# A change to a kernel

A Trainium2 kernel in raw Bass. Each change is traced through the code before it is run; then its result is given, and at the end why.

## The inputs

From the reference program:

~~~python
kernel_name = 'mk_conv_preact_d4_conv_nchw2048_r2_3e54d6'
~~~

The reference program's inputs, by name, type and shape:

~~~text
x: float32 [4, 1024, 32, 32]
L0_conv_cfc_w: float32 [1024, 3]
L0_conv_bn_w: float32 [1024]
L0_conv_bn_b: float32 [1024]
L1_conv_cfc_w: float32 [1024, 3]
L1_conv_bn_w: float32 [1024]
L1_conv_bn_b: float32 [1024]
L2_conv_cfc_w: float32 [1024, 3]
L2_conv_bn_w: float32 [1024]
L2_conv_bn_b: float32 [1024]
L3_conv_conv_w: float32 [1024, 1024, 1, 9]
L3_conv_conv_b: float32 [1024]
L3_conv_prelu_a: float32 []
~~~

## The kernel

This version passes the check below. Parts that the changes do not touch are left out, as marked.

~~~python
import concourse.bass as bass
from concourse import mybir
from contextlib import ExitStack
import itertools
def gated_norm_and_column_scan_kernel(nc, x_cols, w_t, gate_params, conv_bias, prelu_slope, out_cols):
    fp32 = mybir.dt.float32
    fp32r = mybir.dt.float32r
    bf16 = mybir.dt.bfloat16
    fp16 = mybir.dt.float16
    i32 = mybir.dt.int32
    ALU = mybir.AluOpType
    ACT = mybir.ActivationFunctionType
    AX = mybir.AxisListType
    P, CT, COLS, NH = x_cols.shape
    N = 4
    H = NH // N
    C = CT * P
    PIX = H * COLS
    LAYERS = gate_params.shape[1]
    GROUP = C // 32
    NSTAT = 3
    MEDIAN_RANK = C * NSTAT // 2 - 1
    GN_EPS = 1e-5
    FIRST_PULL, FIRST_SPAN = 0.703952253, 2.38924456
    THIRD = 0.375
    BN_DIV = 1.0 / (1.0 + 1e-5) ** 0.5
    HALF = C // 2
    STEPS = 2 * (COLS - 1)
    SEARCH_LO, SEARCH_WIDTH = -149 / 256, 2.0
    MARKS = 8
    SHARES = P // (N * MARKS)
    ROUNDS = 8
    STEP = [SEARCH_WIDTH / MARKS ** (k + 1) for k in range(ROUNDS)]
    MARKED = N * MARKS
    TERMS = MARKED + 2
    VALUES = NSTAT * CT
    EACH = VALUES // SHARES // 2 * P
    COUNT_LIMIT = 2 * MEDIAN_RANK + 0.5 - SHARES * EACH
    BIG = 1e30
    COPY_COL = COLS - 4
    WARM_UPS = 16
    ctx = ExitStack()
    with ctx:
        def sb(name, shape, dt=fp32):
            return ctx.enter_context(nc.sbuf_tensor(name, shape, dt))
        def pb(name, shape, dt=fp32):
            return ctx.enter_context(nc.psum_tensor(name, shape, dt))
        def sem(name):
            return ctx.enter_context(nc.semaphore(name))
        x_sb = sb("x_sb", [P, CT, COLS, NH])
        pairing = ExitStack()
        pairs = pairing.enter_context(nc.sbuf_tensor("pairs", [P, 4 * C + P], fp32))
        pairing.close()
        w_hi = sb("w_hi", [P, CT, C], fp32r)
        landing = ExitStack()
        w_raw = landing.enter_context(nc.sbuf_tensor("w_raw", [P, CT, C], fp32))
# ... lines 57 to 59 left out
        ident = sb("ident", [P, P])
        a_scale = sb("a_scale", [P, N, CT])
        a_shift = sb("a_shift", [P, N, CT])
        g_scale = sb("g_scale", [P, N, CT])
        g_shift = sb("g_shift", [P, N, CT])
        bias = sb("bias", [P, CT])
        neg_bias = sb("neg_bias", [P, CT])
        slope = sb("slope", [P, 1])
        neg_slope = sb("neg_slope", [P, 1])
        scratch = ExitStack()
        def tmp(name, shape, dt=fp32):
            return scratch.enter_context(nc.sbuf_tensor(name, shape, dt))
        bn_parts = tmp("bn_parts", [P, CT, N, 2, 6])
        half_max = tmp("half_max", [P, 2, N, CT])
        last_max = tmp("last_max", [P, N])
        mean_div = tmp("mean_div", [P, N, CT])
        mean_var = tmp("mean_var", [P, N, CT, 2])
        cent = tmp("cent", [P, 1 + NSTAT, N, CT])
        grown = tmp("grown", [P, 2, N, CT])
        unit = tmp("unit", [P, N, NSTAT, CT])
# ... lines 80 to 98 left out
        below = tmp("below", [P, ROUNDS], fp16)
# ... lines 100 to 116 left out
        act_buf = sb("act_buf", [P, HALF])
        both_scale = sb("both_scale", [P, N, CT])
        both_shift = sb("both_shift", [P, N, CT])
        spreading = ExitStack()
        ps_values = spreading.enter_context(nc.psum_tensor("ps_values", [P, 2 * 512], fp32))
        spreading.close()
        ps_prods = pb("ps_prods", [P, 2 * HALF])
        ps_prod = [ps_prods[:, c * HALF:(c + 1) * HALF] for c in range(2)]
        ps_turns = pb("ps_turns", [P, 2 * 512])
        ps_turn = [ps_turns[:, r * 512:(r + 1) * 512] for r in range(2)]
        ps_below = pb("ps_below", [P, 2 * 512])
        ps_group = pb("ps_group", [P, 512])
# ... lines 129 to 132 left out
        ps_second = pb("ps_second", [P, 512])
        ps_var = ps_second[:, 0:N * CT]
        ps_mid = ps_second[:, 64:64 + P]
        ps_med = ps_second[:, 256:256 + N]
        ps_lows = ps_second[:, 384:384 + N]
        ps_warm = ps_below[:, 0:512]
        x_loaded = [[sem(f"x_loaded{ct}_{b}") for b in range(2)] for ct in range(CT)]
        act_summed = sem("act_summed")
        act_shift_done = sem("act_shift_done")
        scale_ready = sem("scale_ready")
        pairs_added = sem("pairs_added")
        pairs_read = sem("pairs_read")
        means_summed = sem("means_summed")
        params_loaded = sem("params_loaded")
        folded = sem("folded")
        masks_started = sem("masks_started")
        masks_ready = sem("masks_ready")
        w_loaded = [sem(f"w_loaded{ct}") for ct in range(CT)]
        w_hi_done = sem("w_hi_done")
        w_lo_done = sem("w_lo_done")
        dve_link = sem("dve_link")
        means_asked = sem("means_asked")
# ... lines 155 to 157 left out
        consts_ready = sem("consts_ready")
# ... lines 159 to 178 left out
        product_done = sem("product_done")
        raw_copied = sem("raw_copied")
        transposed = sem("transposed")
        biased = sem("biased")
        negated = sem("negated")
        above_added = sem("above_added")
        column_added = sem("column_added")
        hi_written = sem("hi_written")
        state_ready = sem("state_ready")
        a_state_read = sem("a_state_read")
        norm_scaled = sem("norm_scaled")
        norm_ready = sem("norm_ready")
# ... lines 191 to 201 left out
        W_THIRDS = 3 * CT
        MASKS = 4
        CONSTS = 11 + 2 * (ROUNDS - 1)
        def w_third(tile, q):
            return tile[:, q // 3, q % 3 * C // 3:(q % 3 + 1) * C // 3]
        def over_rows(v, cts=CT):
            return v[:, :, :].rearrange("p n c -> p c n").unsqueeze(3).broadcast_to([P, cts, N, H])
        def column(w, ct0=0, cts=CT):
            return x_sb[:, ct0:ct0 + cts, bass.ds(w, 1), :].rearrange("p c w m -> p c (w m)")
        def by_image(col):
            return col.rearrange("p c (n h) -> p c n h", n=N)
        waste = [t[:, :].rearrange("p (w h) -> p w h", w=COLS) for t in (ps_prods, ps_turns)]
        def vector_images(ct):
            return N if ct == CT - 1 else 0
        SUMMED = range(1, CT - 1)
        ps_sums = [ps_below[:, r * 512:(r + 1) * 512] for r in range(2)]
        pair_sums = pairs[:, 0:4 * C].rearrange("p (r b w m) -> p r b w m", r=2, b=2, w=COLS // 4)
        ident_mean = pairs[:, 4 * C:4 * C + P]
        act_passes = 1 + sum((1 if ct in SUMMED else 2) * (N - vector_images(ct)) for ct in range(CT))
        def copies(k):
            pair = x_sb[:, k, COPY_COL:COPY_COL + 2, :].rearrange("p w m -> p (w m)")
            each = unit[:, :, k, :].rearrange("p n c -> p c n").unsqueeze(3).broadcast_to([P, CT, N, MARKS])
            return pair.rearrange("p (c n j) -> p c n j", n=N, j=MARKS), each
        def copied(t):
            return x_sb[:, t // 2, COPY_COL + t % 2, :]
# ... lines 227 to 231 left out
        stage_col = stage[:, :].rearrange("p (c m) -> p c m", c=CT)
        @block.sync
        def _(sp):
            for ct in range(CT):
                for b in range(2):
                    cols = slice(b * COLS // 2, (b + 1) * COLS // 2)
                    sp.dma_start(x_sb[:, ct, cols, :], x_cols[:, ct, cols, :]).then_inc(x_loaded[ct][b], 16)
            for ct in range(CT):
                sp.dma_start(w_raw[:, ct, :], w_t[:, ct, :]).then_inc(w_loaded[ct], 16)
            sp.wait_ge(spread_high, LAYERS)
            sp.dma_start(x_sb[:, :, COPY_COL:COLS, :], x_cols[:, :, COPY_COL:COLS, :]).then_inc(x_back, 16)
            sp.wait_ge(state_ready, 4)
            sp.dma_start(stage_col, x_cols[:, :, COLS - 1, :]).then_inc(x_again, 16)
            with sp.Fori(0, COLS - 2) as b:
                w = COLS - 1 - b
                sp.compute_val(w)
                sp.wait_ge(out_ready, b + 1)
                sp.dma_start(stage_col, x_cols[:, :, bass.ds(w - 1, 1), :].rearrange("p c w m -> p c (w m)"))\
                    .then_inc(x_again, 16)
                sp.dma_start(out_cols[bass.ds(w, 1)].rearrange("w p (c m) -> p c (w m)", c=CT), column(w))\
                    .then_inc(out_stored, 16)
            sp.wait_ge(out_ready, COLS - 1)
            sp.dma_start(out_cols[1].rearrange("p (c m) -> p c m", c=CT), column(1)).then_inc(out_stored, 16)
            for q in range(4):
                pair = slice(2 * q, 2 * q + 2)
                sp.wait_ge(column_added, (STEPS - 1) * 4 + q + 5)
                sp.dma_start(out_cols[0].rearrange("p (c m) -> p c m", c=CT)[:, pair, :], column(0, 2 * q, 2))\
                    .then_inc(out_stored, 16)
            sp.wait_ge(out_stored, (COLS + 3) * 16)
        @block.gpsimd
        def _(pool):
            pool.memset(ident[:, :], 0.0).then_inc(masks_started, 1)
            pool.memset(group_ones[:, :], 1.0 / GROUP).then_inc(masks_started, 1)
            pool.memset(ones_bf[:, :], 1.0).then_inc(masks_ready, 1)
            pool.memset(ones[:, :], 1.0).then_inc(masks_ready, 1)
            pool.wait_ge(masks_started, 2)
            pool.affine_select(out=ident[:, :], in_=ident[:, :], compare_op=ALU.not_equal, fill=1.0,
                               base=0, pattern=[[-1, P]], channel_multiplier=1).then_inc(masks_ready, 1)
            quads = P // GROUP
            by_group = group_ones[:, :].rearrange("p (q c) -> p q c", q=quads)
            pool.affine_select(out=by_group, in_=by_group, compare_op=ALU.is_ge, fill=0.0,
                               base=0, pattern=[[-GROUP, quads], [0, GROUP]], channel_multiplier=1)\
                .then_inc(masks_started, 1)
            pool.wait_ge(masks_started, 3)
            pool.affine_select(out=by_group, in_=by_group, compare_op=ALU.is_ge, fill=0.0,
                               base=GROUP - 1, pattern=[[GROUP, quads], [0, GROUP]], channel_multiplier=-1)\
                .then_inc(masks_ready, 1)
            pool.wait_ge(masks_ready, MASKS)
            pool.memset(eights[:, :], 1.0).then_inc(masks_started, 1)
# ... lines 281 to 320 left out
            for k in range(ROUNDS - 1):
                pool.tensor_scalar(moves[:, k, 0:MARKED].rearrange("p (n j) -> p n j", n=N),
                                   own[:, 0:N].unsqueeze(2).broadcast_to([P, N, MARKS]), STEP[k], 0.0,
                                   ALU.mult, ALU.add).then_inc(consts_ready, 1)
                pool.tensor_scalar(moves[:, k, MARKED + 1:TERMS], places[:, 0:1], STEP[k + 1] - STEP[k], 0.0,
                                   ALU.mult, ALU.add).then_inc(consts_ready, 1)
            firsts = ident[:, 0:MARKED].rearrange("p (n j) -> p n j", n=N)[:, :, 0]
            pool.tensor_scalar(ident_mean, ident[:, :], 1.0 / PIX, 0.0, ALU.mult, ALU.add).then_inc(scale_ready, 1)
            for ct in SUMMED:
                for b in range(2):
                    pool.wait_ge(x_loaded[ct][b], 16)
                    if ct - SUMMED[0] >= 2:
                        pool.wait_ge(pairs_read, 2 * (ct - SUMMED[0] - 2) + b + 1)
                    lower, upper = (slice(COLS // 4 * q, COLS // 4 * (q + 1)) for q in (2 * b, 2 * b + 1))
                    pool.tensor_tensor(pair_sums[:, ct % 2, b, :, :], x_sb[:, ct, lower, :], x_sb[:, ct, upper, :], ALU.add)\
                        .then_inc(pairs_added, 1)
            pool.wait_ge(params_loaded, 48)
            pool.tensor_scalar(neg_bias[:, :], bias[:, :], -1.0, 0.0, ALU.mult, ALU.add).then_inc(folded, 1)
            pool.tensor_scalar(neg_slope[:, :], slope[:, :], -1.0, 0.0, ALU.mult, ALU.add).then_inc(folded, 1)
            for layer in range(LAYERS):
                pool.tensor_scalar(params[:, layer, NSTAT, :], params[:, layer, NSTAT, :], BN_DIV, 0.0,
# ... lines 342 to 348 left out
            def split_low():
                for q in itertools.islice(w_thirds, 1):
                    pool.wait_ge(w_hi_done, q // 3 + 1)
                    pool.tensor_tensor(w_third(w_lo, q), w_third(w_raw, q), w_third(w_hi, q).bitcast(fp32), ALU.subtract)\
                        .then_inc(w_lo_done, 1)
# ... lines 354 to 365 left out
        def _(act):
# ... lines 367 to 372 left out
            def plane_sum(plane, func, out, **affine):
                nonlocal passes
                if passes >= 2:
                    act.wait_ge(act_summed, passes - 1)
                act.activation(waste[passes % 2][:, 0:plane.shape[1], :], plane, func,
                               accum_out=out, **affine).then_inc(act_summed, 1)
                passes += 1
            def plane_of(n, ct):
                return x_sb[:, ct, :, n * H:(n + 1) * H]
            for ct in range(CT - 1):
                for b in range(2):
                    act.wait_ge(x_loaded[ct][b], 16)
                mine = range(vector_images(ct), N)
                if ct in SUMMED:
                    act.wait_ge(means_summed, ct - SUMMED[0] + 1)
                else:
                    for n in mine:
                        plane_sum(plane_of(n, ct), ACT.Copy, mean_var[:, n, ct, 0:1], scale=1.0 / PIX)
                act.wait_ge(act_summed, passes)
                act.activation(mean_div[:, mine[0]:N, ct], mean_var[:, mine[0]:N, ct, 0], ACT.Copy,
                               scale=-PIX ** -0.5).then_inc(act_shift_done, 1)
                act.wait_ge(act_shift_done, ct + 1)
                for n in mine:
                    plane_sum(plane_of(n, ct), ACT.Square, mean_var[:, n, ct, 1:2], scale=PIX ** -0.5,
                              bias=mean_div[:, n, ct:ct + 1])
            w_tiles = iter(range(CT))
            def split_high(count):
                for ct in itertools.islice(w_tiles, count):
                    act.wait_ge(w_loaded[ct], 16)
                    act.activation(w_hi[:, ct, :], w_raw[:, ct, :], ACT.Copy).then_inc(w_hi_done, 1)
            def count_signs(layer, k):
                with nc.allow_low_precision(reason="whole numbers up to 384 are exact in float16"):
                    act.activation(act_signs, ps_halves[0], ACT.Sign, bias=moves[:, k, MARKED:MARKED + 1], scale=-1.0,
                                   accum_out=balance[:, k:k + 1]).then_inc(act_counted, 1)
            split_high(3)
            act.wait_ge(consts_ready, CONSTS)
            for layer in range(LAYERS):
                act.wait_ge(unit_ready, 2 * layer + 1)
                act.activation(*copies(1), ACT.Copy).then_inc(act_copied, 1)
                act.wait_ge(spread_low, layer + 1)
                if layer > 0:
# ... lines 414 to 424 left out
            def copy_raw(i, c, r, bank=None):
                half = slice(r * 256, r * 256 + 256)
                act.wait_ge(column_added, i * 4 + (2 * c + r + 3))
                act.activation(act_buf[:, half], ps_prod[c if bank is None else bank][:, half], ACT.Copy)                    .then_inc(raw_copied, 1)
            def biased_sides(i, c, r):
                act.wait_ge(transposed, i * 4 + (2 * c + r + 1))
                for j in range(2):
                    ct = 4 * c + 2 * r + j
                    last = act.activation(act_buf[:, (2 * r + j) * P:(2 * r + j + 1) * P],
                                          ps_turn[r][:, j * P:(j + 1) * P], ACT.Identity,
                                          bias=bias[:, ct:ct + 1])
                last.then_inc(biased, 1)
                for j in range(2):
                    ct = 4 * c + 2 * r + j
                    last = act.activation(ps_below[:, r * 512 + j * P:r * 512 + (j + 1) * P],
                                          ps_turn[r][:, j * P:(j + 1) * P], ACT.Relu,
                                          bias=neg_bias[:, ct:ct + 1], scale=-1.0)
                last.then_inc(negated, 1)
# ... lines 443 to 449 left out
            final = STEPS - 1
            act.wait_ge(product_done, final * 2 + 1)
            for r in range(2):
                copy_raw(final, 0, r)
            for r in range(2):
                biased_sides(final, 0, r)
            for r in range(2):
                act.wait_ge(product_done, final * 2 + 2 + r)
                copy_raw(final, 1, r, bank=1 - r)
                biased_sides(final, 1, r)
        @block.tensor
        def _(pe):
            pe.wait_ge(masks_ready, MASKS)
            pe.wait_ge(consts_ready, CONSTS)
            def keep_warm(count, bank):
                for _ in range(count):
                    pe.matmul(bank[:, :], ones_bf[:, :], ones_bf[:, :].unsqueeze(1).broadcast_to([P, 4, P]), start=True, stop=True)
            pe.wait_ge(x_loaded[0][1], 16)
            keep_warm(10, ps_group)
            pe.wait_ge(scale_ready, 1)
            for ct in SUMMED:
                if ct - SUMMED[0] >= 2:
                    pe.wait_ge(means_summed, ct - SUMMED[0] - 1)
                for b in range(2):
                    pe.wait_ge(pairs_added, 2 * (ct - SUMMED[0]) + b + 1)
                    for q in range(2):
                        last = pe.matmul(ps_sums[ct % 2], ident_mean, pair_sums[:, ct % 2, b, 4 * q:4 * q + 4, :],
                                         start=(b == 0 and q == 0), stop=(b == 1 and q == 1))
                    last.then_inc(pairs_read, 1)
            pe.wait_ge(act_summed, act_passes - 2)
            keep_warm(11, ps_warm)
            flat = "p n c -> p (n c)"
            for layer in range(LAYERS + 1):
                pe.wait_ge(means_asked, layer + 1)
                if layer == 0:
                    pe.matmul(ps_means, group_ones[:, :], cent[:, 1, :, :].rearrange(flat), start=True, stop=True)\
# ... lines 486 to 509 left out
                def over_lanes(counts, k):
                    return counts[:, k:k + 1].broadcast_to([P, P])
# ... lines 512 to 540 left out
            def unit_products(c, k, between=None, part=None, low=None):
                cols = slice(0, HALF) if part is None else slice(part * 256, part * 256 + 256)
                out = ps_prod[0 if part else c][:, cols]
                w_cols = slice(c * HALF + cols.start, c * HALF + cols.stop)
                pe.matmul(out, s_hi[:, k, :], w_hi[:, k, w_cols], start=(k == 0), stop=False)
                if between:
                    between()
                pe.matmul(out, s_hi[:, k, :], w_lo[:, k, w_cols], start=False, stop=False)
                if low:
                    low()
                return pe.matmul(out, s_lo[:, k, :], w_hi[:, k, w_cols],
                                 start=False, stop=(k == CT - 1))
            def turn(r, copies):
                pe.wait_ge(raw_copied, copies)
                for j in range(2):
                    q = 2 * r + j
                    last = pe.transpose(ps_turn[r][:, j * P:(j + 1) * P], act_buf[:, q * P:(q + 1) * P], ident[:, :])
                last.then_inc(transposed, 1)
            def scan_step(i):
                for k in range(4):
                    if k % 2 == 0:
                        pe.wait_ge(state_ready, i * 4 + (k // 2 + 1))
                    if k == 1:
                        unit_products(0, k, lambda: turn(0, i * 4 - 1))
                        turn(1, i * 4)
                    else:
                        unit_products(0, k)
                for k in range(2):
                    unit_products(1, k)
                for k in range(4, CT):
                    if k % 2 == 0:
                        pe.wait_ge(state_ready, i * 4 + (k // 2 + 1))
                    last = unit_products(0, k)
                last.then_inc(product_done, 1)
                unit_products(1, 2)
                unit_products(1, 3, lambda: turn(0, i * 4 + 1)).then_inc(a_state_read, 1)
                turn(1, i * 4 + 2)
                for k in range(4, CT):
                    last = unit_products(1, k)
                last.then_inc(product_done, 1)
            def first_step():
                pe.wait_ge(first_high, 1)
                unit_products(0, 0, low=lambda: pe.wait_ge(first_ready, 1))
                unit_products(1, 0)
                pe.wait_ge(state_ready, 1)
                unit_products(0, 1)
                unit_products(1, 1)
                pe.wait_ge(state_ready, 2)
                for k in range(2, 4):
                    unit_products(0, k)
                pe.wait_ge(state_ready, 3)
                for k in range(4, 6):
                    unit_products(0, k)
                pe.wait_ge(state_ready, 4)
                for k in range(6, CT):
                    last = unit_products(0, k)
                last.then_inc(product_done, 1)
                unit_products(1, 2)
                unit_products(1, 3, lambda: turn(0, 1)).then_inc(a_state_read, 1)
                turn(1, 2)
                for k in range(4, CT):
                    last = unit_products(1, k)
                last.then_inc(product_done, 1)
            def final_step(i):
# ... lines 605 to 623 left out
                for k in range(6, CT):
                    last = unit_products(1, k, part=0)
                last.then_inc(product_done, 1)
                for k in range(5):
                    unit_products(1, k, part=1)
                turn(0, i * 4 + 3)
                for k in range(5, CT):
                    last = unit_products(1, k, part=1)
                last.then_inc(product_done, 1)
                turn(1, i * 4 + 4)
            first_step()
            scan_step(1)
            with pe.Fori(2, STEPS - 2, 2) as i:
# ... lines 637 to 641 left out
        def _(dve):
            links = [0]
            def mark(ins):
                links[0] += 1
                ins.then_inc(dve_link, 1)
                return links[0]
            def after(count):
                dve.wait_ge(dve_link, count)
            def link(ins):
                after(mark(ins))
            def rsqrt_seed(out, a):
                return dve.tensor_scalar(out.bitcast(i32), a.bitcast(i32), -0.5, float(0x5F1FFFF9), ALU.mult, ALU.add)
            def rsqrt_steps(out, a, u, v):
                link(dve.scalar_tensor_tensor(v, u, -THIRD * FIRST_PULL, a, ALU.mult, ALU.mult))
                link(dve.scalar_tensor_tensor(out, v, THIRD * FIRST_PULL * FIRST_SPAN, out, ALU.add, ALU.mult))
                link(dve.tensor_tensor(u, out, out, ALU.mult))
                link(dve.scalar_tensor_tensor(v, u, -1.0 / THIRD ** 2, a, ALU.mult, ALU.mult))
                link(dve.scalar_tensor_tensor(u, v, 10.0 / 3.0, v, ALU.add, ALU.mult))
                link(dve.scalar_tensor_tensor(out, u, 5.0, out, ALU.add, ALU.mult))
            group_var, plane_var = var[:, 0, :, :], var[:, 1, :, :]
            group_rstd, plane_rstd = rstd[:, 0, :, :], rstd[:, 1, :, :]
            def plane_tops(ct, cols, out):
                return dve.tensor_reduce(out, x_sb[:, ct, cols, :].rearrange("p w (n h) -> p n w h", n=N), AX.XY, ALU.max)
            def plane_means(ct):
                first = vector_images(ct)
                dve.wait_ge(pairs_read, 2 * (ct - SUMMED[0]) + 2)
                dve.tensor_reduce(mean_var[:, first:N, ct, 0],
                                  ps_sums[ct % 2].rearrange("p (w n h) -> p n w h", w=4, n=N)[:, first:N, :, :],
                                  AX.XY, ALU.add).then_inc(means_summed, 1)
            for ct in range(CT):
                for b in range(2):
                    dve.wait_ge(x_loaded[ct][b], 16)
                    cols = slice(b * COLS // 2, (b + 1) * COLS // 2)
                    if b == 0 and ct == CT - 1:
                        plane_means(ct - 1)
                    for n in range(vector_images(ct)):
                        last = dve.bn_stats(bn_parts[:, ct, n, b, :], x_sb[:, ct, cols, n * H:(n + 1) * H])
                    if b == 1 and vector_images(ct):
                        link(last)
                        for n in range(vector_images(ct)):
                            dve.bn_aggr(mean_var[:, n, ct, :], bn_parts[:, ct, n, :, :].rearrange("p b s -> p (b s)"))
                    if b == 1 and ct == CT - 1:
                        cols = slice(COLS // 2, 7 * COLS // 8)
                    last = plane_tops(ct, cols, half_max[:, b, :, ct])
                    if b == 0 and 1 < ct < CT - 1:
                        plane_means(ct - 1)
            link(last)
            dve.wait_ge(act_summed, act_passes)
            dve.tensor_copy(cent[:, 1, :, :], mean_var[:, :, :, 0]).then_inc(means_asked, 1)
            halves = mark(dve.tensor_tensor(cent[:, 2, :, :], half_max[:, 0, :, :], half_max[:, 1, :, :], ALU.max))
            dve.tensor_scalar(plane_var, mean_var[:, :, :, 1], PIX / (PIX - 1.0), 1e-30, ALU.mult, ALU.max)
            rest = mark(plane_tops(CT - 1, slice(7 * COLS // 8, COLS), last_max[:, :]))
            after(halves)
            after(rest)
            link(dve.tensor_tensor(cent[:, 2, :, CT - 1], cent[:, 2, :, CT - 1], last_max[:, :], ALU.max))
            def layer_constants():
                dve.memset(a_scale[:, :, :], 1.0)
                dve.memset(a_shift[:, :, :], 0.0)
                dve.wait_ge(masks_ready, MASKS)
                dve.wait_ge(consts_ready, CONSTS)
                dve.wait_ge(params_loaded, 48)
                dve.wait_ge(folded, 2 * LAYERS + 2)
                added = mark(dve.tensor_tensor(fold[:, :], ident[0:2 * N, 0:N], ident[0:2 * N, N:2 * N], ALU.add))
                dve.tensor_copy(cube[:, :, NSTAT, :],
                                params[:, 0, NSTAT + 1, :].unsqueeze(1).broadcast_to([P, N, CT]))
                after(added)
                dve.tensor_scalar(fold[:, :], fold[:, :], -0.5, None, ALU.mult)
# ... lines 709 to 822 left out
            def norm_column(w, count):
                dve.tensor_tensor(by_image(column(w)), by_image(column(w)), over_rows(g_scale), ALU.mult)\
                    .then_inc(norm_scaled, 1)
                dve.wait_ge(norm_scaled, count + 1)
                dve.tensor_tensor(by_image(column(w)), by_image(column(w)), over_rows(g_shift), ALU.add)\
                    .then_inc(norm_ready, 1)
            def state_high(pair, ct0, nth):
                dve.wait_ge(column_added, nth)
                dve.tensor_scalar(s_hi[:, ct0:ct0 + 2, :], pair, 1.0, None, ALU.mult)\
                    .then_inc(hi_written, 1)
            def state_low(pair, ct0, nth):
                dve.wait_ge(hi_written, nth - 4)
                dve.tensor_tensor(s_lo[:, ct0:ct0 + 2, :], pair,
                                  s_hi[:, ct0:ct0 + 2, :].bitcast(fp32), ALU.subtract).then_inc(state_ready, 1)
            def scan_step(i, w, last=False):
                for c in range(2):
                    def add_above(r):
                        y = act_buf[:, r * 256:(r + 1) * 256].rearrange("p (c m) -> p c m", c=2)
                        col = column(w, 4 * c + 2 * r, 2)
                        dve.wait_ge(biased, i * 4 + (2 * c + r + 1))
                        dve.scalar_tensor_tensor(col, y, 0.0, col, ALU.max, ALU.add).then_inc(above_added, 1)
                    def add_below(r):
                        below = ps_below[:, r * 512:r * 512 + 256].rearrange("p (c m) -> p c m", c=2)
                        col = column(w, 4 * c + 2 * r, 2)
                        dve.wait_ge(above_added, i * 4 + (2 * c + r + 1))
                        dve.wait_ge(negated, i * 4 + (2 * c + r + 1))
                        dve.scalar_tensor_tensor(col, below, neg_slope[:, 0:1], col, ALU.mult, ALU.add)\
                            .then_inc(column_added, 1)
                    nth = i * 4 + (2 * c + 5)
                    add_above(0)
                    add_below(0)
                    add_above(1)
                    if not last:
                        if c == 0:
                            dve.wait_ge(a_state_read, i + 1)
                        state_high(column(w, 4 * c, 2), 4 * c, nth)
                        state_low(column(w, 4 * c, 2), 4 * c, nth)
                    add_below(1)
                    if not last:
                        state_high(column(w, 4 * c + 2, 2), 4 * c + 2, nth + 1)
                        state_low(column(w, 4 * c + 2, 2), 4 * c + 2, nth + 1)
            def gated_column(nth):
                dve.wait_ge(x_again, nth * 16)
                dve.tensor_tensor(by_image(stage_col), by_image(stage_col), over_rows(a_scale), ALU.mult)\
                    .then_inc(out_scaled, 1)
                dve.wait_ge(out_scaled, nth)
                dve.tensor_tensor(by_image(stage_col), by_image(stage_col), over_rows(a_shift), ALU.add)\
                    .then_inc(out_shifted, 1)
            def output_column(w, nth, pairs):
                dve.wait_ge(state_ready, pairs)
                dve.wait_ge(out_shifted, nth)
                dve.tensor_tensor(column(w), column(w), stage_col, ALU.add).then_inc(out_ready, 1)
# ... lines 875 to 892 left out
            for q in range(1, 4):
                first_state(2 * q, 2, column_added, q + 1).then_inc(state_ready, 1)
            dve.wait_ge(x_back, 16)
            norm_column(1, 0)
            dve.wait_ge(norm_ready, 1)
            scan_step(0, 1)
            norm_column(2, 1)
            dve.tensor_tensor(both_scale[:, :, :], g_scale[:, :, :], a_scale[:, :, :], ALU.add)
            link(dve.tensor_tensor(both_shift[:, :, :], g_shift[:, :, :], a_shift[:, :, :], ALU.add))
            dve.tensor_tensor(by_image(column(0)), by_image(column(0)), over_rows(both_scale), ALU.mult)\
                .then_inc(kept_scaled, 1)
            dve.wait_ge(kept_scaled, 1)
            dve.tensor_tensor(by_image(column(0)), by_image(column(0)), over_rows(both_shift), ALU.add)\
                .then_inc(first_gated, 1)
            with dve.Fori(1, COLS - 2) as i:
                dve.wait_ge(norm_ready, i + 1)
                scan_step(i, i + 1)
                norm_column(i + 2, i + 1)
            dve.wait_ge(norm_ready, COLS - 1)
            scan_step(COLS - 2, COLS - 1)
            gated_column(1)
# ... lines 914 to 922 left out
def kernel(x, L0_conv_cfc_w, L0_conv_bn_w, L0_conv_bn_b, L1_conv_cfc_w, L1_conv_bn_w, L1_conv_bn_b,
# ... lines 924 to 929 left out
    p, ct = 128, c // 128
# ... lines 931 to 938 left out
    bias = np.ascontiguousarray(by_tile(L3_conv_conv_b)[:, 0, :])
# ... lines 940 to 942 left out
    args = [nc.dram_tensor(name, a.shape, mybir.dt.from_np(a.dtype), kind="ExternalInput").ap()
            for name, a in arrays.items()]
    out = nc.dram_tensor("out_cols", (w, p, ct * n * h), mybir.dt.float32, kind="ExternalOutput").ap()
# ... lines 946 to 949 left out
~~~

## The check

Each version is built for the chip and then run in the instruction-level simulator with its race detector on. The run must end, and the outputs must be finite and agree with the reference within bounds. A version can fail by a data race, a semaphore race, a deadlock, NaN or inf, wrong values, a read of memory that it has not written, or a refusal by the build. The simulator fills memory that was never written with NaN and refuses most reads of bytes that still belong to an earlier tile.

## Change 1, to the kernel above

~~~diff
--- before.py
+++ after.py
@@ -69,11 +69,12 @@
         scratch = ExitStack()
         def tmp(name, shape, dt=fp32):
             return scratch.enter_context(nc.sbuf_tensor(name, shape, dt))
-        bn_parts = tmp("bn_parts", [P, CT, N, 2, 6])
+        pilot = tmp("pilot", [P, N, CT])
         half_max = tmp("half_max", [P, 2, N, CT])
         last_max = tmp("last_max", [P, N])
         mean_div = tmp("mean_div", [P, N, CT])
-        mean_var = tmp("mean_var", [P, N, CT, 2])
+        squares_mean = tmp("squares_mean", [P, N, CT])
+        apart = tmp("apart", [P, 2, N, CT])
         cent = tmp("cent", [P, 1 + NSTAT, N, CT])
         grown = tmp("grown", [P, 2, N, CT])
         unit = tmp("unit", [P, N, NSTAT, CT])
@@ -136,6 +137,8 @@
         ps_med = ps_second[:, 256:256 + N]
         ps_lows = ps_second[:, 384:384 + N]
         ps_warm = ps_below[:, 0:512]
+        ps_last_below = [ps_group[:, 0:P], ps_second[:, 0:P]]
+        ps_last_above = [t[:, 0:P] for t in ps_turn]
         x_loaded = [[sem(f"x_loaded{ct}_{b}") for b in range(2)] for ct in range(CT)]
         act_summed = sem("act_summed")
         act_shift_done = sem("act_shift_done")
@@ -143,6 +146,7 @@
         pairs_added = sem("pairs_added")
         pairs_read = sem("pairs_read")
         means_summed = sem("means_summed")
+        pilot_ready = sem("pilot_ready")
         params_loaded = sem("params_loaded")
         folded = sem("folded")
         masks_started = sem("masks_started")
@@ -182,6 +186,7 @@
         biased = sem("biased")
         negated = sem("negated")
         above_added = sem("above_added")
+        last_raised = sem("last_raised")
         column_added = sem("column_added")
         hi_written = sem("hi_written")
         state_ready = sem("state_ready")
@@ -211,13 +216,11 @@
         def by_image(col):
             return col.rearrange("p c (n h) -> p c n h", n=N)
         waste = [t[:, :].rearrange("p (w h) -> p w h", w=COLS) for t in (ps_prods, ps_turns)]
-        def vector_images(ct):
-            return N if ct == CT - 1 else 0
-        SUMMED = range(1, CT - 1)
-        ps_sums = [ps_below[:, r * 512:(r + 1) * 512] for r in range(2)]
+        PILOT_COL = COLS // 4
+        ps_sums = [ps_below[:, r * 512:r * 512 + NH] for r in range(2)]
         pair_sums = pairs[:, 0:4 * C].rearrange("p (r b w m) -> p r b w m", r=2, b=2, w=COLS // 4)
         ident_mean = pairs[:, 4 * C:4 * C + P]
-        act_passes = 1 + sum((1 if ct in SUMMED else 2) * (N - vector_images(ct)) for ct in range(CT))
+        act_passes = 1 + N * CT
         def copies(k):
             pair = x_sb[:, k, COPY_COL:COPY_COL + 2, :].rearrange("p w m -> p (w m)")
             each = unit[:, :, k, :].rearrange("p n c -> p c n").unsqueeze(3).broadcast_to([P, CT, N, MARKS])
@@ -267,6 +270,8 @@
             pool.wait_ge(masks_started, 2)
             pool.affine_select(out=ident[:, :], in_=ident[:, :], compare_op=ALU.not_equal, fill=1.0,
                                base=0, pattern=[[-1, P]], channel_multiplier=1).then_inc(masks_ready, 1)
+            pool.wait_ge(masks_ready, 3)
+            pool.tensor_scalar(ident_mean, ident[:, :], 1.0 / PIX, 0.0, ALU.mult, ALU.add).then_inc(scale_ready, 1)
             quads = P // GROUP
             by_group = group_ones[:, :].rearrange("p (q c) -> p q c", q=quads)
             pool.affine_select(out=by_group, in_=by_group, compare_op=ALU.is_ge, fill=0.0,
@@ -325,15 +330,20 @@
                 pool.tensor_scalar(moves[:, k, MARKED + 1:TERMS], places[:, 0:1], STEP[k + 1] - STEP[k], 0.0,
                                    ALU.mult, ALU.add).then_inc(consts_ready, 1)
             firsts = ident[:, 0:MARKED].rearrange("p (n j) -> p n j", n=N)[:, :, 0]
-            pool.tensor_scalar(ident_mean, ident[:, :], 1.0 / PIX, 0.0, ALU.mult, ALU.add).then_inc(scale_ready, 1)
-            for ct in SUMMED:
+            def pair_add(ct, b, w0, count):
+                lower, upper = (slice(COLS // 4 * q + w0, COLS // 4 * q + w0 + count) for q in (2 * b, 2 * b + 1))
+                pool.tensor_tensor(pair_sums[:, ct % 2, b, w0:w0 + count, :], x_sb[:, ct, lower, :], x_sb[:, ct, upper, :],
+                                   ALU.add).then_inc(pairs_added, 1)
+            for ct in range(1, CT):
                 for b in range(2):
                     pool.wait_ge(x_loaded[ct][b], 16)
-                    if ct - SUMMED[0] >= 2:
-                        pool.wait_ge(pairs_read, 2 * (ct - SUMMED[0] - 2) + b + 1)
-                    lower, upper = (slice(COLS // 4 * q, COLS // 4 * (q + 1)) for q in (2 * b, 2 * b + 1))
-                    pool.tensor_tensor(pair_sums[:, ct % 2, b, :, :], x_sb[:, ct, lower, :], x_sb[:, ct, upper, :], ALU.add)\
-                        .then_inc(pairs_added, 1)
+                    if ct >= 3:
+                        pool.wait_ge(pairs_read, 2 * (ct - 2) + b + 1)
+                    if ct == CT - 1 and b == 1:
+                        pair_add(ct, b, 0, COLS // 8)
+                        pair_add(ct, b, COLS // 8, COLS // 8)
+                    else:
+                        pair_add(ct, b, 0, COLS // 4)
             pool.wait_ge(params_loaded, 48)
             pool.tensor_scalar(neg_bias[:, :], bias[:, :], -1.0, 0.0, ALU.mult, ALU.add).then_inc(folded, 1)
             pool.tensor_scalar(neg_slope[:, :], slope[:, :], -1.0, 0.0, ALU.mult, ALU.add).then_inc(folded, 1)
@@ -379,21 +389,14 @@
                 passes += 1
             def plane_of(n, ct):
                 return x_sb[:, ct, :, n * H:(n + 1) * H]
-            for ct in range(CT - 1):
+            for ct in range(CT):
+                act.wait_ge(pilot_ready, ct + 1)
+                act.activation(mean_div[:, :, ct], pilot[:, :, ct], ACT.Copy, scale=-PIX ** -0.5 / H).then_inc(act_shift_done, 1)
+                act.wait_ge(act_shift_done, ct + 1)
                 for b in range(2):
                     act.wait_ge(x_loaded[ct][b], 16)
-                mine = range(vector_images(ct), N)
-                if ct in SUMMED:
-                    act.wait_ge(means_summed, ct - SUMMED[0] + 1)
-                else:
-                    for n in mine:
-                        plane_sum(plane_of(n, ct), ACT.Copy, mean_var[:, n, ct, 0:1], scale=1.0 / PIX)
-                act.wait_ge(act_summed, passes)
-                act.activation(mean_div[:, mine[0]:N, ct], mean_var[:, mine[0]:N, ct, 0], ACT.Copy,
-                               scale=-PIX ** -0.5).then_inc(act_shift_done, 1)
-                act.wait_ge(act_shift_done, ct + 1)
-                for n in mine:
-                    plane_sum(plane_of(n, ct), ACT.Square, mean_var[:, n, ct, 1:2], scale=PIX ** -0.5,
+                for n in range(N):
+                    plane_sum(plane_of(n, ct), ACT.Square, squares_mean[:, n, ct:ct + 1], scale=PIX ** -0.5,
                               bias=mean_div[:, n, ct:ct + 1])
             w_tiles = iter(range(CT))
             def split_high(count):
@@ -404,6 +407,7 @@
                 with nc.allow_low_precision(reason="whole numbers up to 384 are exact in float16"):
                     act.activation(act_signs, ps_halves[0], ACT.Sign, bias=moves[:, k, MARKED:MARKED + 1], scale=-1.0,
                                    accum_out=balance[:, k:k + 1]).then_inc(act_counted, 1)
+            act.wait_ge(pairs_read, 2 * CT)
             split_high(3)
             act.wait_ge(consts_ready, CONSTS)
             for layer in range(LAYERS):
@@ -453,32 +457,45 @@
                 copy_raw(final, 0, r)
             for r in range(2):
                 biased_sides(final, 0, r)
-            for r in range(2):
-                act.wait_ge(product_done, final * 2 + 2 + r)
-                copy_raw(final, 1, r, bank=1 - r)
-                biased_sides(final, 1, r)
+            act.wait_ge(product_done, final * 2 + 2)
+            copy_raw(final, 1, 0, bank=1)
+            biased_sides(final, 1, 0)
+            act.wait_ge(product_done, final * 2 + 3)
+            act.wait_ge(column_added, final * 4 + 6)
+            for j in range(2):
+                part = slice((2 + j) * P, (3 + j) * P)
+                act.activation(act_buf[:, part], ps_prod[0][:, part], ACT.Copy).then_inc(raw_copied, 1)
+            for j in range(2):
+                act.wait_ge(transposed, final * 4 + 4 + j)
+                act.activation(ps_below[:, 512 + j * P:512 + (j + 1) * P], ps_last_below[j], ACT.Relu,
+                               bias=neg_bias[:, CT - 2 + j:CT - 1 + j], scale=-1.0).then_inc(negated, 1)
         @block.tensor
         def _(pe):
-            pe.wait_ge(masks_ready, MASKS)
-            pe.wait_ge(consts_ready, CONSTS)
             def keep_warm(count, bank):
                 for _ in range(count):
                     pe.matmul(bank[:, :], ones_bf[:, :], ones_bf[:, :].unsqueeze(1).broadcast_to([P, 4, P]), start=True, stop=True)
-            pe.wait_ge(x_loaded[0][1], 16)
-            keep_warm(10, ps_group)
             pe.wait_ge(scale_ready, 1)
-            for ct in SUMMED:
-                if ct - SUMMED[0] >= 2:
-                    pe.wait_ge(means_summed, ct - SUMMED[0] - 1)
+            for b in range(2):
+                pe.wait_ge(x_loaded[0][b], 16)
+                for w in range(b * COLS // 2, (b + 1) * COLS // 2):
+                    last = pe.matmul(ps_sums[0], ident_mean, x_sb[:, 0, w, :], start=(w == 0), stop=(w == COLS - 1))
+                last.then_inc(pairs_read, 1)
+            added = 0
+            for ct in range(1, CT):
+                if ct >= 2:
+                    pe.wait_ge(means_summed, ct - 1)
                 for b in range(2):
-                    pe.wait_ge(pairs_added, 2 * (ct - SUMMED[0]) + b + 1)
-                    for q in range(2):
-                        last = pe.matmul(ps_sums[ct % 2], ident_mean, pair_sums[:, ct % 2, b, 4 * q:4 * q + 4, :],
-                                         start=(b == 0 and q == 0), stop=(b == 1 and q == 1))
+                    parts = 2 if ct == CT - 1 and b == 1 else 1
+                    for part in range(parts):
+                        added += 1
+                        pe.wait_ge(pairs_added, added)
+                        for w in range(part * COLS // 8, COLS // 4 if part == parts - 1 else COLS // 8):
+                            last = pe.matmul(ps_sums[ct % 2], ident_mean, pair_sums[:, ct % 2, b, w, :],
+                                             start=(b == 0 and w == 0), stop=(b == 1 and w == COLS // 4 - 1))
                     last.then_inc(pairs_read, 1)
-            pe.wait_ge(act_summed, act_passes - 2)
-            keep_warm(11, ps_warm)
             flat = "p n c -> p (n c)"
+            pe.wait_ge(masks_ready, MASKS)
+            pe.wait_ge(consts_ready, CONSTS)
             for layer in range(LAYERS + 1):
                 pe.wait_ge(means_asked, layer + 1)
                 if layer == 0:
@@ -550,6 +567,12 @@
                     low()
                 return pe.matmul(out, s_lo[:, k, :], w_hi[:, k, w_cols],
                                  start=False, stop=(k == CT - 1))
+            def last_turns(copies):
+                for j in range(2):
+                    pe.wait_ge(raw_copied, copies + j)
+                    part = act_buf[:, (2 + j) * P:(3 + j) * P]
+                    pe.transpose(ps_last_below[j], part, ident[:, :])
+                    pe.transpose(ps_last_above[j], part, ident[:, :]).then_inc(transposed, 1)
             def turn(r, copies):
                 pe.wait_ge(raw_copied, copies)
                 for j in range(2):
@@ -630,7 +653,7 @@
                 for k in range(5, CT):
                     last = unit_products(1, k, part=1)
                 last.then_inc(product_done, 1)
-                turn(1, i * 4 + 4)
+                last_turns(i * 4 + 4)
             first_step()
             scan_step(1)
             with pe.Fori(2, STEPS - 2, 2) as i:
@@ -662,38 +685,34 @@
             group_rstd, plane_rstd = rstd[:, 0, :, :], rstd[:, 1, :, :]
             def plane_tops(ct, cols, out):
                 return dve.tensor_reduce(out, x_sb[:, ct, cols, :].rearrange("p w (n h) -> p n w h", n=N), AX.XY, ALU.max)
+            def plane_pilot(ct):
+                dve.tensor_reduce(pilot[:, :, ct], x_sb[:, ct, PILOT_COL, :].rearrange("p (n h) -> p n h", n=N), AX.X, ALU.add)\
+                    .then_inc(pilot_ready, 1)
             def plane_means(ct):
-                first = vector_images(ct)
-                dve.wait_ge(pairs_read, 2 * (ct - SUMMED[0]) + 2)
-                dve.tensor_reduce(mean_var[:, first:N, ct, 0],
-                                  ps_sums[ct % 2].rearrange("p (w n h) -> p n w h", w=4, n=N)[:, first:N, :, :],
-                                  AX.XY, ALU.add).then_inc(means_summed, 1)
+                dve.wait_ge(pairs_read, 2 * ct + 2)
+                return dve.tensor_reduce(cent[:, 1, :, ct], ps_sums[ct % 2].rearrange("p (n h) -> p n h", n=N), AX.X, ALU.add)
             for ct in range(CT):
-                for b in range(2):
-                    dve.wait_ge(x_loaded[ct][b], 16)
-                    cols = slice(b * COLS // 2, (b + 1) * COLS // 2)
-                    if b == 0 and ct == CT - 1:
-                        plane_means(ct - 1)
-                    for n in range(vector_images(ct)):
-                        last = dve.bn_stats(bn_parts[:, ct, n, b, :], x_sb[:, ct, cols, n * H:(n + 1) * H])
-                    if b == 1 and vector_images(ct):
-                        link(last)
-                        for n in range(vector_images(ct)):
-                            dve.bn_aggr(mean_var[:, n, ct, :], bn_parts[:, ct, n, :, :].rearrange("p b s -> p (b s)"))
-                    if b == 1 and ct == CT - 1:
-                        cols = slice(COLS // 2, 7 * COLS // 8)
-                    last = plane_tops(ct, cols, half_max[:, b, :, ct])
-                    if b == 0 and 1 < ct < CT - 1:
-                        plane_means(ct - 1)
+                dve.wait_ge(x_loaded[ct][0], 16)
+                plane_pilot(ct)
+                plane_tops(ct, slice(0, COLS // 2), half_max[:, 0, :, ct])
+                if ct > 0:
+                    plane_means(ct - 1).then_inc(means_summed, 1)
+                dve.wait_ge(x_loaded[ct][1], 16)
+                last = plane_tops(ct, slice(COLS // 2, 7 * COLS // 8 if ct == CT - 1 else COLS), half_max[:, 1, :, ct])
             link(last)
+            halves = mark(dve.tensor_tensor(cent[:, 2, :, :], half_max[:, 0, :, :], half_max[:, 1, :, :], ALU.max))
+            plane_means(CT - 1).then_inc(means_asked, 1)
+            rest = mark(plane_tops(CT - 1, slice(7 * COLS // 8, COLS), last_max[:, :]))
+            off, off_square = apart[:, 0, :, :], apart[:, 1, :, :]
+            dve.wait_ge(means_asked, 1)
             dve.wait_ge(act_summed, act_passes)
-            dve.tensor_copy(cent[:, 1, :, :], mean_var[:, :, :, 0]).then_inc(means_asked, 1)
-            halves = mark(dve.tensor_tensor(cent[:, 2, :, :], half_max[:, 0, :, :], half_max[:, 1, :, :], ALU.max))
-            dve.tensor_scalar(plane_var, mean_var[:, :, :, 1], PIX / (PIX - 1.0), 1e-30, ALU.mult, ALU.max)
-            rest = mark(plane_tops(CT - 1, slice(7 * COLS // 8, COLS), last_max[:, :]))
+            link(dve.scalar_tensor_tensor(off, mean_div[:, :, :], PIX ** 0.5, cent[:, 1, :, :], ALU.mult, ALU.add))
             after(halves)
             after(rest)
-            link(dve.tensor_tensor(cent[:, 2, :, CT - 1], cent[:, 2, :, CT - 1], last_max[:, :], ALU.max))
+            dve.tensor_tensor(cent[:, 2, :, CT - 1], cent[:, 2, :, CT - 1], last_max[:, :], ALU.max)
+            link(dve.tensor_tensor(off_square, off, off, ALU.mult))
+            link(dve.tensor_tensor(plane_var, squares_mean[:, :, :], off_square, ALU.subtract))
+            link(dve.tensor_scalar(plane_var, plane_var, PIX / (PIX - 1.0), 1e-30, ALU.mult, ALU.max))
             def layer_constants():
                 dve.memset(a_scale[:, :, :], 1.0)
                 dve.memset(a_shift[:, :, :], 0.0)
@@ -834,6 +853,19 @@
                 dve.wait_ge(hi_written, nth - 4)
                 dve.tensor_tensor(s_lo[:, ct0:ct0 + 2, :], pair,
                                   s_hi[:, ct0:ct0 + 2, :].bitcast(fp32), ALU.subtract).then_inc(state_ready, 1)
+            def last_pair(i, w):
+                col = column(w, CT - 2, 2)
+                above = stage_col[:, CT - 2:CT, :]
+                for j in range(2):
+                    dve.wait_ge(transposed, i * 4 + 4 + j)
+                    dve.tensor_scalar(above[:, j, :], ps_last_above[j], bias[:, CT - 2 + j:CT - 1 + j], 0.0, ALU.add, ALU.max)\
+                        .then_inc(last_raised, 1)
+                dve.wait_ge(last_raised, 2)
+                dve.tensor_tensor(col, col, above, ALU.add).then_inc(above_added, 1)
+                below = ps_below[:, 512:512 + 256].rearrange("p (c m) -> p c m", c=2)
+                dve.wait_ge(above_added, i * 4 + 4)
+                dve.wait_ge(negated, i * 4 + 5)
+                dve.scalar_tensor_tensor(col, below, neg_slope[:, 0:1], col, ALU.mult, ALU.add).then_inc(column_added, 1)
             def scan_step(i, w, last=False):
                 for c in range(2):
                     def add_above(r):
@@ -851,6 +883,9 @@
                     nth = i * 4 + (2 * c + 5)
                     add_above(0)
                     add_below(0)
+                    if last and c == 1:
+                        last_pair(i, w)
+                        break
                     add_above(1)
                     if not last:
                         if c == 0:
@@ -897,14 +932,20 @@
             dve.wait_ge(norm_ready, 1)
             scan_step(0, 1)
             norm_column(2, 1)
-            dve.tensor_tensor(both_scale[:, :, :], g_scale[:, :, :], a_scale[:, :, :], ALU.add)
-            link(dve.tensor_tensor(both_shift[:, :, :], g_shift[:, :, :], a_shift[:, :, :], ALU.add))
+            dve.wait_ge(norm_ready, 2)
+            scan_step(1, 2)
+            norm_column(3, 2)
+            link(dve.tensor_tensor(both_scale[:, :, :], g_scale[:, :, :], a_scale[:, :, :], ALU.add))
             dve.tensor_tensor(by_image(column(0)), by_image(column(0)), over_rows(both_scale), ALU.mult)\
                 .then_inc(kept_scaled, 1)
+            dve.wait_ge(norm_ready, 3)
+            scan_step(2, 3)
+            norm_column(4, 3)
+            link(dve.tensor_tensor(both_shift[:, :, :], g_shift[:, :, :], a_shift[:, :, :], ALU.add))
             dve.wait_ge(kept_scaled, 1)
             dve.tensor_tensor(by_image(column(0)), by_image(column(0)), over_rows(both_shift), ALU.add)\
                 .then_inc(first_gated, 1)
-            with dve.Fori(1, COLS - 2) as i:
+            with dve.Fori(3, COLS - 2) as i:
                 dve.wait_ge(norm_ready, i + 1)
                 scan_step(i, i + 1)
                 norm_column(i + 2, i + 1)
~~~

### Trace

1. Hunks in order.
   - Tiles: `bn_parts` and `mean_var` go; `pilot`, `squares_mean`, `apart` come.
   - `ps_last_below` (in `ps_group`, `ps_second`) and `ps_last_above` (in `ps_turn`) are new PSUM views. `pilot_ready` and `last_raised` are new semaphores.
   - `ps_sums` shrinks to NH columns per bank, and `act_passes = 1 + N * CT`.
   - Pool: `ident_mean` is written earlier. Pair adds cover ct 1..CT-1, the last one in two parts.
   - ACT: a pilot shift and one Square pass per plane, then a `pairs_read` wait before `split_high`. The tail's last pair is rewritten.
   - PE: ct 0 is summed straight from `x_sb`, warm-ups go, mask waits move down, `last_turns` is added.
   - DVE: pilots, means into `cent[:, 1]`, variance from shifted squares, `last_pair`, and two peeled scan steps.

2. Sizes. `copies` needs 2·NH = CT·N·MARKS. C=1024 (from nchw2048's two HALF banks of 512) gives CT=8, so NH=128 and H=32. `waste` viewed as 1024/COLS against H gives COLS=32, PIX=1024. The removed tiles took 1536+256 bytes per partition and the new ones take 128+128+256, so space falls. The scratch region's later overlays are left out.

3. Pool start. `ident_mean` reads `ident` after `masks_ready` 3. The increments issued before that wait are ones_bf, ones and the ident select, exactly three; the fourth comes after it. PE waits `scale_ready` 1 before its first matmul and touches no mask until the moved waits. `ident_mean` lies in `pairs`, which shares bytes with `w_hi`; step 6 takes that up.

4. Sum counts. `pairs_read` is 2 after ct 0, then 2·ct+b+1 after each half. Pool at ct=3, b=0 waits 2·1+0+1=3, which is ct=1, b=0 consumed: the right slot. At ct=2 slot 0 is untouched, since ct 0 used no pair buffer. At ct=7, b=1 it waits 12, which is ct=5, b=1. `pairs_added` reaches 12 through ct 6, 13 for ct 7 b 0, then 14 and 15 for the parts w 0..3 and 4..7. PE's `added` walks the same numbers and its ranges are 0..3 and 4..7. `stop` falls on b=1, w=7; `start` on b=0, w=0 only.

5. Banks of `ps_sums`. PE at ct=2 writes bank 0 after `means_summed` 1, the DVE read of ct 0. At ct=7 it waits 6, covering ct=5 in bank 1. DVE at ct runs `plane_means(ct - 1)`, waiting `pairs_read` 2·ct. Can this cycle? PE's sum of ct-1 needs means of ct-3, already issued, and Pool needs only loads and older reads. No cycle in the printed lines. The reduce takes [P,4,32] from PSUM to [P,4], one PSUM input.

6. `w_hi` over `pairs`. ACT now runs `act.wait_ge(pairs_read, 2 * CT)`, 16. The total is 2+7·2=16, the last increment on the last matmul that reads both `pair_sums` and `ident_mean`. The Trainium skill's TensorE page says matmuls complete in program order, so every earlier read is done. That closes the overlay.

7. ACT statistics. DVE writes `pilot` from column 8, in the first half already waited for. ACT waits `pilot_ready` ct+1, writes `mean_div`, waits `act_shift_done`, waits both halves, then does four Squares. Passes: 32 plus the initial one counted by `1 +`; the old sum was 1+8+24=33 as well, so the hidden starting value still fits. Two-buffer `waste` reuse keeps its `passes - 1` wait.
   Arithmetic: bias is −p/√PIX with p the pilot mean, so the accumulator is E[(x−p)²]. `off` = −p+mean and variance = squares − off². That is correct, and the cancellation is small because p is near the mean.

8. Early `means_asked`. It now fires on `plane_means(CT - 1)`, before DVE waits `act_summed`. Could PE write a bank that ACT's Squares still use as waste (`ps_prods`, `ps_turns`)? The printed matmul writes `ps_means`, whose placement is left out; `ps_group` and `ps_second` lie outside the waste banks. Later layer work needs the variance or unit values, which DVE makes after `dve.wait_ge(act_summed, act_passes)`. No collision follows from printed lines. `cent[:, 1]` for ct 0..6 was written earlier in DVE's FIFO, and `link(last)` lies between.

9. DVE merge. `off` reads `cent[:, 1]` after `means_asked` 1 and `mean_div` after `act_summed`. `cent[:, 2]` is patched after `halves` and `rest`. `off_square`, the subtract and the in-place scale are each linked. Every operand is written first; no unwritten byte is read.

10. Final copies, with i = STEPS-1 and base 4i. ACT's (0,0), (0,1), (1,0) copies bring `raw_copied` to 4i+3, and the two new halves to 4i+4 and 4i+5. `last_turns` waits 4i+4+j. `transposed` likewise goes to 4i+4 and 4i+5, incremented on the second transpose of each j. Both readers wait those values.
   The second half of `act_buf` and `ps_below` bank 1 are overwritten after `column_added` 4i+6. With four first-state increments that is c=0, r=1 added, the last reader of both.

11. Does the j=0 transpose overwrite `ps_turn[0]` while ACT still reads it for (1,0)? Its `raw_copied` increment sits on a copy behind `biased_sides(final, 1, 0)`. The Trainium skill's PSUM page gives ScalarE a strict FIFO queue, so those reads precede it. Then j=0 uses `ps_group` and `ps_turn[0]`, j=1 `ps_second` and `ps_turn[1]`; ACT and DVE read different banks from each other and from PE's next writes. That is why the transpose is doubled.

12. `last_pair`. `above` overwrites rows 6..7 of `stage_col`. The SP's last stage load is column 1, and `output_column` for it must read first. Its placement is left out; SP stores column 1 ahead of column 0, which fits that order. `last_raised` 2 covers both halves, `above_added` becomes 4i+4, `negated` 4i+5, and `column_added` ends at 4i+8, SP's q=3 value. relu(x+b) − slope·relu(−x−b) is the same PReLU.

13. Peeled scan: i=1 is column 2 with `norm_column(3, 2)`, i=2 is column 3 with `norm_column(4, 3)`, then Fori from 3. Nothing is skipped or repeated. Each `both_` tile is linked before use, and `kept_scaled` guards the in-place shift.

14. Forecast: no fault follows from the printed lines. The riskiest new access is the `ps_turn[0]` overwrite in `last_turns`, closed by `pe.wait_ge(raw_copied, copies + j)`. The remaining risk lies in hidden lines: the bank of `ps_means`, the scratch overlays and the place of the last `output_column`. A pass is expected.

Verdict before the run: it passes the check (chance of passing: 83 in 100).

### Result

The version passed the check.

## Why change 1 passed

A near version failed with a data race:

~~~text
RaceCondition: Single-core race (core 0)
WRITE(w_hi) without proper synchronization with prior op READ(pairs) which is PE instruction #113, but this WRITE is only synchronized with PE instructions through #112.
Prior Instruction I-754 :  PE Matmult wait:S[pairs_added]>=11 out=[dt.float32@ps_below_set:[[1024, 128], [1, 128]]] in=[dt.float32@pairs_set:[[4224, 128], [1, 128]], dt.float32@pairs_set+4096:[[4224, 128], [1, 128]]] start_tensor_calc=True stop_tensor_calc=False tile_size=(128, 128) tile_position=(0, 0) 
[cut]
~~~

From that version to this one:

~~~diff
--- before.py
+++ after.py
@@ -408,4 +408,5 @@
                     act.activation(act_signs, ps_halves[0], ACT.Sign, bias=moves[:, k, MARKED:MARKED + 1], scale=-1.0,
                                    accum_out=balance[:, k:k + 1]).then_inc(act_counted, 1)
+            act.wait_ge(pairs_read, 2 * CT)
             split_high(3)
             act.wait_ge(consts_ready, CONSTS)
~~~

The near version broke at `w_hi` over `pairs`: `pairing.close()` lets `w_hi` take those bytes. In the old code ACT waited `act.wait_ge(means_summed, ct - SUMMED[0] + 1)`, 6 at ct 6, and DVE's sixth `plane_means` had waited `pairs_read` 12, the old total. The change deletes that ACT wait.

What remains is `act.wait_ge(pilot_ready, ct + 1)`. At ct 7, DVE's pilot follows `plane_means(5)`, which waited `pairs_read` 12: the end of tile 5. That wait covers PE's first 32 + 5·16 = 112 summing matmuls and no later one. Tile 6 starts with #113, which waits `pairs_added` 11. The message names exactly that: `WRITE(w_hi)` synchronized only through #112, and a read of `pairs` at `wait:S[pairs_added]>=11`. The second operand at +4096 is `ident_mean`, since 4·C = 4096.

The single differing line, `act.wait_ge(pairs_read, 2 * CT)`, waits 16: 2 for tile 0 and 2 for each of seven more, the last on the final summing matmul. The Trainium skill's TensorE page says matmuls complete in program order, so all reads of `pairs` are over before `split_high(3)`. The deciding rule, from the message, is that a write needs proper synchronization, here a wait, covering another engine's earlier reads of the same bytes. Neither version was run on a chip.

The trace in hindsight. The forecast was right. Step 6 decided it: `w_hi` shares bytes with `pairs`, and the total 2 + 7·2 = 16 covers every reader. It did not say that the removed `means_summed` wait had done this before, nor that the remaining pilot route reaches only 12. Step 14 ranked the `ps_turn[0]` overwrite above this place; the near run shows the overlay failing without its wait.



Steps 8 and 12 rested on left-out lines (the place of `ps_means`, the last `output_column`), and step 2 left the scratch overlays open. Step 7's claim that the pilot lies near the mean was a guess about the data. The simulator run met no fault from these; the chip remains not run.

To carry over. When a change removes a wait from an engine that later writes an overlaid buffer, count which read its remaining waits reach: here `pilot_ready` reached `pairs_read` 12 of 16, and only the explicit wait covered the rest.
